# A change to a kernel

A Trainium2 kernel in raw Bass. Each change is traced through the code before it is run; then its result is given, and at the end why.

## The inputs

From the reference program:

~~~python
kernel_name = 'mk_flamingo_gated_d2_seqx_r4_4f5c08'
~~~

The reference program's inputs, by name, type and shape:

~~~text
x: float32 [8, 100, 256]
ctx_1024: float32 [8, 361, 256]
g_xattn: float32 [2]
g_ffn: float32 [2]
L0_xattn_w_ref: float32 [256, 512]
L0_xattn_b_ref: float32 [512]
L0_xattn_w_attn: float32 [256, 768]
L0_xattn_b_attn: float32 [768]
L0_xattn_w_proj: float32 [256, 256]
L0_xattn_b_proj: float32 [256]
L0_ffn_clip_x: float32 [1]
L0_ffn_clip_down: float32 [1]
L0_ffn_w_gate: float32 [704, 256]
L0_ffn_w_up: float32 [704, 256]
L0_ffn_w_down: float32 [256, 704]
L1_xattn_w_q: float32 [256, 256]
L1_xattn_b_q: float32 [256]
L1_xattn_w_k: float32 [256, 256]
L1_xattn_b_k: float32 [256]
L1_xattn_w_v: float32 [256, 256]
L1_xattn_b_v: float32 [256]
L1_xattn_w_o: float32 [256, 256]
L1_xattn_b_o: float32 [256]
L1_ffn_gate_w: float32 [256, 8]
L1_ffn_gate_b: float32 [8]
L1_ffn_w1: float32 [8, 256, 1024]
L1_ffn_b1: float32 [8, 1024]
L1_ffn_w2: float32 [8, 1024, 256]
L1_ffn_b2: float32 [8, 256]
~~~

## The kernel

This version passes the check below. Parts that the changes do not touch are left out, as marked.

~~~python
from contextlib import ExitStack
import concourse.bass as bass
from concourse import mybir
ALU = mybir.AluOpType
ACT = mybir.ActivationFunctionType
F32 = mybir.dt.float32
F16 = mybir.dt.float16
I32 = mybir.dt.int32
U8 = mybir.dt.uint8
X = mybir.AxisListType.X
XY = mybir.AxisListType.XY
P = 128
WS = 16.0
MAGIC = 12582912.0
EPS = 1e-5
QMAX = 127.0
BIG = 1e30
def flamingo(nc, x, ctx_seq, g_xattn, g_ffn,
# ... lines 19 to 22 left out
    B, T, D = x.shape
    TC = ctx_seq.shape[1]
    NT = B * T
    H = 16
    DH = D // H
    KC = D // P
    NTILE = -(-NT // P)
# ... lines 30 to 35 left out
    E = w1.shape[0]
    DF = w1.shape[2]
    FC = DF // P
# ... lines 39 to 41 left out
    KROWS = 4 * DH
    IROW = 96
    KX = IROW + H
# ... lines 45 to 47 left out
    HM = H // 2
# ... lines 49 to 54 left out
    of = out.rearrange("b t d -> (b t) d")
    q_dram = nc.dram_tensor("q_scratch", (H, 2, DH, NT), F16, kind="Internal").ap()
# ... lines 57 to 60 left out
    with top:
        def sb(name, shape, dt=F32, es=top):
            return es.enter_context(nc.sbuf_tensor(name, shape, dt))
        def sem(name):
            return top.enter_context(nc.semaphore(name))
# ... lines 66 to 71 left out
        xr = sb("xr", [P, NTILE, D])
        xn = sb("xn", [P, NTILE, D])
# ... lines 74 to 78 left out
        mv = sb("mv", [P, NTILE, 2])
        veps = sb("veps", [P, NTILE])
        rstd = sb("rstd", [P, NTILE])
        mhalf = sb("mhalf", [P, NTILE])
# ... lines 83 to 119 left out
        in_first = region(150176, 212960)
        in_ffn = region(171008, 201856)
# ... lines 122 to 127 stand in the diff
        s_wr = [sem(f"raw_weights_loaded{k}") for k in range(4)]
        s_const = sem("constants_made")
        s_zero = sem("values_padding_cleared")
        s_tanh = sem("gates_through_tanh")
# ... lines 132 to 137 stand in the diff
        s_wd = sem("wide_product_done")
        s_wh = sem("wide_high_half_done")
        s_wf = sem("wide_tile_freed")
# ... lines 141 to 157 left out
        s_nm = sem("max_rows_laid")
        s_nd = sem("maxima_turned")
# ... lines 160 to 165 stand in the diff
        s_vl = sem("second_values_staged")
        s_vc = [sem(f"second_values_laid{p}") for p in range(2)]
        s_out = sem("output_written")
        def split3(pe, out_ap, lh, ll, rh, rl, first, last):
# ... lines 170 to 193 stand in the diff
                    pe.wait_ge(s_xn, k * NTILE + t + 1)
                last = nc.tensor.transpose(wide[n % 4][:, t0:t0 + tn], xn[0:tn, t, kc * P:(kc + 1) * P],
                                           ident[0:tn, 0:tn])
            last.then_inc(s_wd, 1)
        def project_T(pe, n, wh, wl, mb):
            for t0, t1 in ((0, WIDE0), (WIDE0, NT)):
                for kc in range(KC):
                    last = split3(pe, wide[n % 4][:, t0:t1], wh[:, kc, mb * P:(mb + 1) * P],
                                  wl[:, kc, mb * P:(mb + 1) * P], xTh[:, kc, t0:t1], xTl[:, kc, t0:t1],
                                  kc == 0, kc == KC - 1)
            last.then_inc(s_wd, 1)
        def wide_hi(act, n, dst, bias=None):
            act.wait_ge(s_wd, n + 1)
            src = wide[n % 4][:, 0:NT]
            if bias is None:
                nc.scalar.activation(dst, src, ACT.Copy).then_inc(s_wh, 1)
            else:
                nc.scalar.activation(dst, src, ACT.Identity, bias=bias).then_inc(s_wh, 1)
        def wide_lo(dve, n, hi, dst, bias=None, nh=None):
            dve.wait_ge(s_wh, (n if nh is None else nh) + 1)
            src = wide[n % 4][:, 0:NT]
            if bias is None:
                nc.vector.tensor_tensor(dst, src, hi, ALU.subtract).then_inc(s_wf, 1)
            else:
                nc.vector.scalar_tensor_tensor(out=dst, in0=src, scalar=bias, in1=hi, op0=ALU.add,
                                               op1=ALU.subtract).then_inc(s_wf, 1)
        step = [0]
        def dve_bias_in(dve, l):
            nc.vector.tensor_scalar(bpr[:, l, :], bpr[:, l, :], tg[:, l:l + 1], None, ALU.mult).then_inc(s_dve, 1)
            step[0] += 1
            dve.wait_ge(s_dve, step[0])
# ... lines 225 to 227 left out
            dve.wait_ge(s_dve, step[0])
# ... lines 229 to 231 left out
        KS = [KSa[0:KX, p] for p in range(2)]
# ... lines 233 to 240 left out
        qh = in_first("qh", [P, KC, NT], F16)
        ql = in_first("ql", [P, KC, NT], F16)
# ... lines 243 to 248 left out
        qh1, ql1 = (xna[:, m * NT:(m + 1) * NT].bitcast(F16).rearrange("p (k n) -> p k n", k=KC) for m in range(2))
# ... lines 250 to 328 left out
        def pe_SM(pe, j, o, h, layer, smn):
            p = o % 2
            if h % HM == 0:
                loads = 6 * (j + o // 2 + 1) if layer == 0 else 6 * (B // 2) + 2 * (j + o // 2 + 1)
                pe.wait_ge(s_ks[p][h // HM], 16 * loads)
# ... lines 334 to 435 left out
        def dve_lo_T(dve, j, o, kc, n, nh):
            p = o % 2
            dve.wait_ge(s_mh, nh + 1)
            nc.vector.tensor_tensor(cTl[p][:, kc, :], misc[TB[kc]][:, 0:TC], cTh[p][:, kc, :],
                                    ALU.subtract).then_inc(s_mf, 1)
        def dve_lo_K(dve, j, o, k, n, nh):
            p, l, mb = o % 2, k // 2, k % 2
            dve.wait_ge(s_mh, nh + 1)
            nc.vector.scalar_tensor_tensor(out=kc_[l][p][:, mb, 1, :], in0=misc[KB[k]][:, 0:TC],
                                           scalar=bcol[:, 2 + l, mb:mb + 1], in1=kc_[l][p][:, mb, 0, :],
                                           op0=ALU.add, op1=ALU.subtract).then_inc(s_mf, 1)
# ... lines 447 to 454 left out
        def dve_max(dve, j, o, h, layer, smn):
            p = o % 2
            dve.wait_ge(s_smd, 2 * H * j + H * o + h + smn + 1)
            if layer == 0:
                dve.sem_inc(s_rb, 1)
# ... lines 460 to 464 left out
        def dve_norm(dve, j, o, bsum):
# ... lines 466 to 470 left out
            nc.vector.tensor_tensor(aall[:, bass.ds(2 * j + o, 1), :].rearrange("p a (h d) -> p (a h) d", h=H),
                                    pv[:, :, 0:DH], rden[:, :].unsqueeze(2).to_broadcast([T, H, DH]),
                                    ALU.mult).then_inc(s_nrm, 1)
# ... lines 474 to 477 left out
        def sp_ctx(sp, j, o):
            p = o % 2
            b = 2 * j + o
            src = ctx_seq[bass.ds(b, 1), :, :].rearrange("a t d -> (a t) d")
# ... lines 482 to 490 stand in the diff
                             ).then_inc(s_qw, 16)
        def sp_keys_out(sp, j, o, l):
            p = o % 2
            for mb in range(KC):
                sp.dma_start(k_dram[l][bass.ds(2 * j + o, 1), mb * HM:(mb + 1) * HM, :, :, :].rearrange(
                    "b h d s t -> (b h d) (s t)"), kc_[l][p][:, mb, :, :].rearrange("p s t -> p (s t)")
                    ).then_inc(s_kw[l][p], 16)
        def sp_queries_in(sp, j, o, mb):
            hs = slice(mb * HM, (mb + 1) * HM)
            src = q_dram[hs, :, :, bass.ds((2 * j + o) * T, T)].rearrange("h a d t -> (a d) h t")
            for s_ in range(2):
                sp.dma_start(QS[o % 2][s_:KROWS:2, hs, :], src).then_inc(s_ks[o % 2][mb], 16)
        def sp_keys_in(sp, j, o, hs, dst, dram, own, done):
            b = 2 * j + o
            if own:
                src = dram[hs, :, :, bass.ds(b * T, T)].rearrange("h d s t -> (d s) h t")
            else:
                src = dram[bass.ds(b, 1), hs].rearrange("b h d s t -> (d s) (b h) t")
            for a in range(2):
                sp.dma_start(dst[a * 2 * DH:(a + 1) * 2 * DH, hs, :], src).then_inc(done, 16)
        def sp_stack0(sp, j, o, mb, written=None, count=0):
# ... lines 512 to 514 left out
            if written is not None:
                sp.wait_ge(written, count)
            sp_keys_in(sp, j, o, hs, KS[p][0:KROWS, :, T:S0], k_dram[0], False, s_ks[p][mb])
        def sp_keys1(sp, j, o, g):
            p, hs = o % 2, slice(g * HG, (g + 1) * HG)
            sp_keys_in(sp, j, o, hs, KS[p][0:KROWS, :, 0:TC], k_dram[1], False, s_kg[p][g])
        with nc.Block() as block:
            @block.sync
            def _(sp):
                sp.dma_start(xr[:, 0:FULL, :], xf[0:FULL * P, :].rearrange("(t p) d -> p t d", p=P)).then_inc(s_x, 16)
                sp.wait_ge(s_pad, 1)
                sp.dma_start(xr[0:LAST, FULL, :], xf[FULL * P:NT, :]).then_inc(s_x, 16)
# ... lines 527 to 530 left out
                for m, w in enumerate((w_k, w_v, w_q, w_o)):
                    sp.dma_start(r_l1[m], w.rearrange("(k p) n -> p k n", p=P)).then_inc(s_wr[2], 16)
# ... lines 533 to 539 stand in the diff
                sp.wait_ge(s_mf, 2)
                sp_ctx(sp, 0, 2)
                sp.wait_ge(s_mf, 4)
                sp_keys_out(sp, 0, 0, 0)
                sp.wait_ge(s_qw, 16 * 8)
# ... lines 545 to 559 left out
                def block_weights_in(dst, src):
                    sp.dma_start(dst[:, 0:NIB - 1, :], src[0:FI, :].rearrange("(i p) d -> p i d", p=P)).then_inc(s_fw, 16)
                    sp.dma_start(dst[0:LASTI, NIB - 1, :], src[FI:NI, :]).then_inc(s_fw, 16)
                def round0(j, u, ctx, keys, nxt, weights=False):
                    n0 = MISC0 + MISCR * (2 * j + u)
                    p = u % 2
                    if ctx or weights:
                        sp.wait_ge(s_mf, n0 + 2)
# ... lines 568 to 571 left out
                    if keys:
                        sp.wait_ge(s_mf, n0 + NK0[1] + 1)
# ... lines 574 to 579 left out
                        sp.wait_ge(s_mf, n0 + NK0[3] + 1)
# ... lines 581 to 583 left out
                    if nxt:
                        sp.wait_ge(s_mf, n0 + (NW0 if keys else 2) + 1)
# ... lines 586 to 599 left out
            def _(pool):
                nc.gpsimd.memset(xr[:, FULL, :], 0.0).then_inc(s_pad, 1)
# ... lines 602 to 620 left out
                pool.wait_ge(s_xn, NTILE)
                for p in range(2):
# ... lines 623 to 628 stand in the diff
                pool.wait_ge(s_zero, 1)
                pool.wait_ge(s_wf, 8)
                own_values(0, 0)
                def masks(j, u, nxt):
                    for g in range(H // HG):
# ... lines 634 to 637 left out
                        pool.sem_inc(s_mb, 1)
# ... lines 639 to 649 left out
            def _(act):
                for k, (dst, src) in enumerate((
# ... lines 652 to 659 left out
                    act.dma_start(dst, src, allow_slow_non_contiguous=k <= 4).then_inc(s_bias, 16)
# ... lines 661 to 668 left out
                for dst, src in (
# ... lines 670 to 675 left out
                    act.dma_start(dst, src).then_inc(s_small, 16)
# ... lines 677 to 701 left out
                act.wait_ge(s_wf, 10)
# ... lines 703 to 740 left out
            def _(pe):
# ... lines 742 to 745 left out
                pe.wait_ge(s_wf, 2)
                for mb in range(KC):
                    project_T(pe, 2 + mb, wah, wal, mb)
                for mb in range(KC):
                    pe.wait_ge(s_wf, 4 + mb - 3)
                    project_T(pe, 4 + mb, wah, wal, KC + mb)
                for n in range(2):
                    pe.wait_ge(s_wf, 6 + n - 3)
# ... lines 754 to 761 left out
                for n in range(2):
                    pe.wait_ge(s_wf, 8 + n - 3)
# ... lines 764 to 771 left out
                pe.wait_ge(s_wf, 10)
                for o in range(2):
                    n0 = 6 * o
                    for kc in range(KC):
                        pe_T(pe, 0, o, kc, n0 + kc)
# ... lines 777 to 782 stand in the diff
                        pe_SM(pe, 0, 0, h, 0, 0)
                pe_N(pe, 0, 0, 0, 15)
                def turning(k):
# ... lines 786 to 792 left out
                    for i, ib in enumerate(ibs):
# ... lines 794 to 802 left out
                def round0(j, u, keys, nxt, first=False, weights=False):
                    n0 = MISC0 + MISCR * (2 * j + u)
# ... lines 805 to 838 left out
            def _(dve):
                for p in range(2):
# ... lines 841 to 847 stand in the diff
                nc.vector.tensor_scalar(bcol[:, :, :], bcol[:, :, :], WS, None, ALU.mult).then_inc(s_biasp, 1)
                dve.wait_ge(s_wh8, 1)
                nc.vector.scalar_tensor_tensor(out=wal[:, :, :], in0=r_attn, scalar=WS, in1=wah[:, :, :],
# ... lines 851 to 857 stand in the diff
                for mb in range(KC):
                    wide_lo(dve, 4 + mb, skh[:, mb, :], skl[:, mb, :], bcol[:, 1, mb:mb + 1])
# ... lines 860 to 866 stand in the diff
                                     (wpl[:, 0, :, :], r_proj, wph[:, 0, :, :])):
                    last = nc.vector.scalar_tensor_tensor(out=dst, in0=src, scalar=WS, in1=hi, op0=ALU.mult,
                                                          op1=ALU.subtract)
                last.then_inc(s_split, 1)
                for n in range(2):
# ... lines 872 to 877 left out
                    last.then_inc(s_wf, 1)
                for n, dsts in ((8, ((w1kh[:, 0], w1kl[:, 0]), (wvh[:, :, 1], wvl[:, :, 1]))),
                                (9, ((w1kh[:, 1], w1kl[:, 1]), (wph[:, 1], wpl[:, 1])))):
                    dve.wait_ge(s_wh, n + 1 - 2)
                    for i, (hi, lo) in enumerate(dsts):
                        last = nc.vector.scalar_tensor_tensor(
                            out=lo, in0=wide[n % 4][:, 512 * i:512 * i + 512].rearrange("p (k n) -> p k n", k=KC),
                            scalar=WS, in1=hi, op0=ALU.mult, op1=ALU.subtract)
                    last.then_inc(s_wf, 1)
                dve.wait_ge(s_zero, 1)
                for p in range(2):
                    nc.vector.memset(Vc[p][:, :, :, DH:VW], WS)
# ... lines 890 to 896 stand in the diff
                    for k in range(4):
                        dve_lo_K(dve, 0, o, k, 6 * o + 2 + k, 6 * o + 2 + k)
# ... lines 899 to 916 left out
                def round0(j, u, keys, nxt, first=False, weights=False):
                    i = 2 * j + u
                    n0 = MISC0 + MISCR * i
# ... lines 920 to 949 left out
                nc.vector.tensor_scalar(wm[:, :], wm[:, :], 1.0 / QMAX, None, ALU.mult).then_inc(s_fm, 1)
# ... lines 951 to 953 left out
                for ib in range(NIB):
                    n = P if ib < NIB - 1 else LASTI
                    nc.vector.tensor_scalar(rg[0:n, ib, :], rg[0:n, ib, :], winv[0:n, ib:ib + 1], magic[0:n, 0:1],
                                            ALU.mult, ALU.add).then_inc(s_fg, 1)
# ... lines 958 to 973 left out
        PLAN = (["a0", "a1", "p0", "p1", "sd", "xm", "xb", "x0", "x1"]
# ... lines 975 to 977 left out
        U = {name: 10 + k for k, name in enumerate(PLAN)}
# ... lines 979 to 983 left out
        def pe_free(pe, name):
            pe.wait_ge(s_wf, U[name] - 3)
# ... lines 986 to 991 left out
        def act_attT(act, kc, name):
            act.wait_ge(s_wd, U[name] + 1)
            src = W(name).rearrange("p (a n) -> p a n", a=2)[:, :, 0:4 * T]
            nc.scalar.activation(aTh[:, kc, :].rearrange("p (a n) -> p a n", a=2), src, ACT.Copy).then_inc(s_wh, 1)
        def dve_attT(dve, kc, name):
            dve.wait_ge(s_wh, UH[name] + 1)
            src = W(name).rearrange("p (a n) -> p a n", a=2)[:, :, 0:4 * T]
            nc.vector.tensor_tensor(aTl[:, kc, :].rearrange("p (a n) -> p a n", a=2), src,
                                    aTh[:, kc, :].rearrange("p (a n) -> p a n", a=2), ALU.subtract).then_inc(s_wf, 1)
        def pe_out_proj(pe, l, names):
            for t, (t0, tn) in enumerate(TT):
# ... lines 1003 to 1005 left out
                for kc in range(KC):
                    last = split3(pe, W(names[t // 4])[0:tn, o0:o0 + D], aTh[:, kc, t0:t0 + tn],
                                  aTl[:, kc, t0:t0 + tn], wph[:, l, kc, :], wpl[:, l, kc, :], kc == 0, kc == KC - 1)
# ... lines 1009 to 1012 left out
        def dve_residual(dve, names, scalar):
            for name, rows, t0, t1 in tile_groups(*names):
                dve.wait_ge(s_wd, U[name] + 1)
                o0 = (t0 % 4) * D
                ins = nc.vector.scalar_tensor_tensor(
                    out=xr[0:rows, t0:t1, :], in0=W(name)[0:rows, o0:o0 + (t1 - t0) * D].rearrange(
                        "p (t d) -> p t d", d=D), scalar=scalar[0:rows, :], in1=xr[0:rows, t0:t1, :],
                    op0=ALU.mult, op1=ALU.add)
# ... lines 1021 to 1026 stand in the diff
                    dve.wait_ge(s_dve, step[0])
        def pe_max_bcast(pe, nm_, nb_, k):
            pe.wait_ge(s_am, k)
            pe_free(pe, nm_)
            nc.tensor.transpose(W(nm_)[0:1, 0:P], small[:, 2:3], ident[:, :]).then_inc(s_wd, 1)
            pe.wait_ge(s_wf, U[nm_] + 1)
            nc.tensor.matmul(W(nb_)[:, 0:1], ones[0:1, :], row1[:, :], start=True, stop=True).then_inc(s_wd, 1)
        def dve_max_bcast(dve, nm_, nb_, clip, col):
            dve.wait_ge(s_wd, U[nm_] + 1)
            nc.vector.tensor_reduce(row1[:, :], W(nm_)[0:1, 0:P], X, ALU.max).then_inc(s_wf, 1)
            dve.wait_ge(s_wd, U[nb_] + 1)
            nc.vector.tensor_scalar(small[:, col:col + 1], W(nb_)[:, 0:1], clip, None, ALU.mult).then_inc(s_wf, 1)
            dve.wait_ge(s_wf, U[nb_] + 1)
            nc.vector.reciprocal(small[:, col + 1:col + 2], small[:, col:col + 1]).then_inc(s_dve, 1)
            step[0] += 1
            dve.wait_ge(s_dve, step[0])
# ... lines 1043 to 1057 left out
        with nc.Block() as block:
            @block.gpsimd
            def _(pool):
                pool_rstd(pool, 1)
            @block.scalar
            def _(act):
# ... lines 1064 to 1067 left out
                for ib in range(NIB):
                    n = P if ib < NIB - 1 else LASTI
                    act.wait_ge(s_wd, U[f"gate{ib}"] + 1)
                    if ib >= 2:
                        act.wait_ge(s_wf, U[f"up{ib - 2}"] + 1)
# ... lines 1073 to 1080 left out
            def _(pe):
# ... lines 1082 to 1084 left out
                pe.wait_ge(s_wf, U["a1"] + 1)
# ... lines 1086 to 1097 left out
                pe.wait_ge(s_wf, U["x1"] + 1)
# ... lines 1099 to 1121 left out
            def _(dve):
                def link(ins):
                    ins.then_inc(s_dve, 1)
                    step[0] += 1
                    dve.wait_ge(s_dve, step[0])
                link(nc.vector.memset(small[:, :], 0.0))
                dve.wait_ge(s_b1t, 1)
                nc.vector.tensor_scalar(b1c[:, :, :].rearrange("p e f -> p (e f)"), b1T, WS, None, ALU.mult)
                for kc in range(KC):
                    dve_attT(dve, kc, f"a{kc}")
                for k in range(KC):
                    last = nc.vector.tensor_scalar(dgd[:, k, :], ident[:, :], wm[:, 2 * NIB + k:2 * NIB + k + 1], None,
# ... lines 1134 to 1140 stand in the diff
                                        ).then_inc(s_am, 1)
                dve.wait_ge(s_wd, U["sd"] + 1)
                nc.vector.tensor_copy(sdb[:, :], W("sd")[:, 0:D]).then_inc(s_wf, 1)
                dve_max_bcast(dve, "xm", "xb", clipt[:, 0:1], 4)
                link(nc.vector.tensor_scalar(xn[:, :, :], xn[:, :, :], small[:, 5:6], MAGIC, ALU.mult, ALU.add))
                nc.vector.tensor_scalar(xn[:, :, :], xn[:, :, :], MAGIC + QMAX, MAGIC - QMAX - 1.0, ALU.min, ALU.max
                                        ).then_inc(s_xq, 1)
                nc.vector.tensor_scalar(fac[:, 0:2, :].rearrange("p m i -> p (m i)"), wm[:, 0:2 * NIB], small[:, 4:5],
                                        None, ALU.mult).then_inc(s_sc, 1)
                dve.wait_ge(s_sc, 1)
                for kc in range(KC):
                    dve.wait_ge(s_wd, U[f"x{kc}"] + 1)
                    nc.vector.tensor_scalar(xTh[:, kc, :], W(f"x{kc}")[:, 0:NT], -MAGIC, None, ALU.add).then_inc(s_wf, 1)
                link(nc.vector.memset(hmx[:, :], 0.0))
                for ib in range(NIB + 1):
                    if ib < NIB:
                        n = P if ib < NIB - 1 else LASTI
                        dve.wait_ge(s_th, ib + 1)
                        dve.wait_ge(s_wd, U[f"up{ib}"] + 1)
                        nc.vector.scalar_tensor_tensor(out=hid[0:n, ib, :], in0=W(f"up{ib}")[0:n, 0:NT],
                                                       scalar=fac[0:n, 1, ib:ib + 1], in1=th[ib % 2][0:n, :],
                                                       op0=ALU.mult, op1=ALU.mult).then_inc(s_wf, 2)
                    if ib > 0:
                        i = ib - 1
                        n = P if i < NIB - 1 else LASTI
                        dve.wait_ge(s_wf, U[f"up{i}"] + 1)
# ... lines 1167 to 1178 left out
                for name, rows, t0, t1 in tile_groups("y0", "y1"):
                    dve.wait_ge(s_wd, U[name] + 1)
# ... lines 1181 to 1184 left out
                    if t1 in (4, NTILE):
                        ins.then_inc(s_wf, 1)
                        dve.wait_ge(s_wf, U[name] + 1)
# ... lines 1188 to 1199 left out
        QB = 16 * 8
# ... lines 1201 to 1212 left out
        NWS = 2 * E
        LATE = 2 * (E - 3)
# ... lines 1215 to 1219 left out
        NS = (2 * NT + E * (P - 1)) // P
# ... lines 1221 to 1228 left out
        def pool_step_load(pool, n):
# ... lines 1230 to 1236 left out
            else:
                e = E - 1 - (n - 1) // 2
                if n % 2 == 1:
                    src, dst = w1[e].rearrange("(k p) n -> p k n", p=P), stg[1].rearrange("p (k n) -> p k n", k=KC)
                else:
                    src, dst = w2[e].rearrange("(f p) n -> p f n", p=P), stg[0].rearrange("p (f n) -> p f n", f=FC)
                pool.dma_start(dst, src).then_inc(s_ws[n % 2], 16)
        def pool_biases_low(pool):
            pool.wait_ge(s_whi, 1)
            nc.gpsimd.tensor_scalar(b2p[0:2, :], b2p[0:2, :], rsel[0:2, :], None, ALU.mult).then_inc(s_cr, 1)
            pool.wait_ge(s_cr, 3)
            nc.gpsimd.tensor_tensor(b2p[0:2, :], stg[0][0:2, :], b2p[0:2, :], ALU.subtract).then_inc(s_b2, 1)
# ... lines 1249 to 1264 left out
        def dve_step_low(dve, e, m, n, raw):
            dve.wait_ge(s_whi, n + 1)
            dve.sem_inc(s_lb, 1)
            hi, lo = (split_half(e, m, r) for r in range(2))
            nc.vector.scalar_tensor_tensor(out=lo, in0=in_blocks(raw, m), scalar=WS, in1=hi, op0=ALU.mult,
                                           op1=ALU.subtract).then_inc(s_wlo, 1)
# ... lines 1271 to 1281 left out
        def pool_late_load(pool, n):
            raw, loaded, _ = late_raw(n)
            if n == LATE + 1:
                pool.wait_ge(s_wlo, LATE - 1)
            elif n == LATE + 4:
                pool.wait_ge(s_wd, U["o_a1"] + 1)
# ... lines 1288 to 1304 left out
        with nc.Block() as block:
            @block.sync
            def _(sp):
# ... lines 1308 to 1320 stand in the diff
                    i = 2 * j + u
                    if nxt:
# ... lines 1323 to 1325 left out
                    if keys:
                        for g in range(H // HG):
                            sp.wait_ge(s_std, STN + NST1 * i + 3 * (g + 1))
                            sp_keys1(sp, j, u + 2, g)
                            if g % 2 == 1:
                                sp_queries_in(sp, j, u + 2, g // 2)
# ... lines 1332 to 1336 left out
            def _(pool):
# ... lines 1338 to 1362 left out
                pool.wait_ge(s_wd, U["q1"] + 1)
# ... lines 1364 to 1374 left out
            def _(act):
                nc.scalar.activation(gts[:, 1:2], gts[:, 1:2], ACT.Exp)
                for kc in range(KC):
# ... lines 1378 to 1383 stand in the diff
                nc.scalar.activation(stg[0][0:2, :], stg[0][0:2, :], ACT.Copy, scale=WS).then_inc(s_whi, 1)
                for q in range(2):
# ... lines 1386 to 1388 left out
                def round1(j, o, first, nxt, e, m, full):
                    for t in range(NST1):
# ... lines 1391 to 1393 left out
                        if t in HIT1:
                            act_step_part(act, e, m, full, HIT1.index(t))
# ... lines 1396 to 1405 left out
            def _(pe):
                def unread():
                    nc.tensor.matmul(misc[1], qh1[:, 0, 0:P], qh1[:, 0, 0:512], start=True, stop=True)
                for kc in range(KC):
                    pe_free(pe, f"q_x{kc}")
                    transpose_rows(pe, U[f"q_x{kc}"], kc, 2)
                pe.wait_ge(s_wf, U["q_x1"] + 1)
                for mb in range(KC):
# ... lines 1414 to 1420 stand in the diff
                pe_N(pe, 0, 0, SMN, None)
                def round1(j, o, first, nxt):
                    h = 0
                    for t in range(NST1):
# ... lines 1425 to 1431 left out
                        if nxt:
                            for _ in range(SMH1[t]):
# ... lines 1434 to 1437 left out
                        if t in PVT1:
                            pe_PV(pe, j, o, PVT1.index(t), 1, STN, NBN)
# ... lines 1440 to 1443 left out
                round1(B // 2 - 1, 1, False, False)
                pe_PV(pe, B // 2 - 1, 1, H // HG - 1, 1, STN, NBN)
# ... lines 1446 to 1452 stand in the diff
                for mb in range(KC):
                    wide_lo(dve, U[f"q{mb}"], qh1[:, mb, :], ql1[:, mb, :], bcol[:, 4, mb:mb + 1], UH[f"q{mb}"])
# ... lines 1455 to 1477 left out
        ew = in_moe("tile_weights_ready", [1, NS], I32)
# ... lines 1479 to 1501 left out
        both = over_aT(NTILE * E, F16)
# ... lines 1503 to 1508 left out
        ohp = brp[:, 0:NP_ * NS].rearrange("p (i a) -> p i a", i=NP_)
        emp = brp[:, NP_ * NS:NP_ * NS + NS * E].rearrange("p (a b) -> p a b", a=NS)
        ezp = brp[:, NP_ * NS + NS * E:NP_ * NS + NS * E + NS]
# ... lines 1512 to 1516 left out
        sls = PS[:, 7, 0:3 * NS].rearrange("p (j a) -> p j a", j=3)
# ... lines 1518 to 1523 left out
        s_xh = sem("rows_high_halves_made")
        s_xl = sem("rows_low_halves_made")
# ... lines 1526 to 1532 stand in the diff
        s_sl = sem("slots_filled")
        s_ix = sem("slot_tokens_made")
        s_em = sem("tile_experts_made")
        s_cs = sem("slot_shares_made")
# ... lines 1537 to 1545 left out
        s_yh = sem("expert_product_high_part_shared_out")
        s_ys = sem("expert_product_shared_out")
        HF = FC // 2
# ... lines 1549 to 1555 stand in the diff
                sp.dma_start(x_dram[NT:NT + P, :], zrow[:, :, :].rearrange("p l d -> p (l d)")).then_inc(s_xw, 16)
                sp.wait_ge(s_xl, 1)
                sp.dma_start(x_dram[0:4 * P, :].rearrange("(t p) d -> p t d", p=P),
# ... lines 1559 to 1567 left out
            def _(pool):
                for n in range(LATE + 1, LATE + 4):
# ... lines 1570 to 1578 left out
                for i, (t0, t1) in enumerate(((0, 4), (4, NTILE))):
                    pool.wait_ge(s_xh, i + 1)
                    nc.gpsimd.tensor_tensor(xhl[:, t0:t1, 1, :], xn[:, t0:t1, :], xhl[:, t0:t1, 0, :],
                                            ALU.subtract).then_inc(s_xl, 1)
# ... lines 1583 to 1605 left out
                pool.wait_ge(s_out, 16 * NS)
            @block.scalar
            def _(act):
                def act_step(act, n):
                    raw, loaded, count = late_raw(n)
                    act.wait_ge(loaded, count)
# ... lines 1612 to 1619 left out
                for i, (t0, t1) in enumerate(((0, 4), (4, NTILE))):
                    act.wait_ge(s_xn, 3 * NTILE + t1)
                    nc.scalar.activation(xhl[:, t0:t1, 0, :], xn[:, t0:t1, :], ACT.Copy).then_inc(s_xh, 1)
                act.wait_ge(s_wd, U["m_x0"] + 1)
# ... lines 1624 to 1649 left out
                act.wait_ge(s_cs, 1)
# ... lines 1651 to 1659 left out
            def _(pe):
                for kc in range(KC):
                    pe_attT(pe, kc, f"o_a{kc}")
                pe.wait_ge(s_wf, U["o_a1"] + 1)
# ... lines 1664 to 1669 left out
                pe.wait_ge(s_wf, U["o_p1"] + 1)
# ... lines 1671 to 1690 left out
                def turn(a):
                    pe.wait_ge(s_xg[a % 3], 16 * (a // 3 + 1))
                    if a >= 1:
                        pe.wait_ge(s_th, a)
                        pe.wait_ge(s_tl, a)
                    for l in range(2):
                        for kc in range(KC):
                            last = nc.tensor.matmul(TB_[l][:, kc, :], xg[a % 3][:, l, kc * P:(kc + 1) * P], id16,
                                                    start=(kc == 0), stop=(kc == KC - 1), skip_group_check=True)
                    last.then_inc(s_tT, 1)
# ... lines 1701 to 1704 left out
                def hidden(a, ready, behind_all=False):
# ... lines 1706 to 1709 left out
                    pe.wait_ge(s_wlo, NWS if behind_all else ready)
# ... lines 1711 to 1720 left out
                def outcome(a, ready):
# ... lines 1722 to 1730 left out
                    nc.tensor.matmul(YB_[a % 2][:, 0:D], k2, b2p[:, bass.ds((NWS - ready) * (D // 2), D)], start=False,
                                     stop=True, skip_group_check=True).then_inc(s_yd, 1)
                pe.wait_ge(s_em, 1)
# ... lines 1734 to 1749 stand in the diff
                        turn(a + 2)
                    if a + 1 < NS:
                        hidden(a + 1, er[a + 1], True)
                    outcome(a, er[a])
            @block.vector
            def _(dve):
                def link(ins):
                    ins.then_inc(s_dve, 1)
                    step[0] += 1
                    dve.wait_ge(s_dve, step[0])
                def dve_step(dve, n):
                    dve_step_low(dve, *step_of(n), n, late_raw(n)[0])
# ... lines 1762 to 1773 stand in the diff
                    dve_step(dve, n)
                dve.wait_ge(s_lgd, 1)
                for rows, t0, t1 in ((P, 0, FULL), (LAST, FULL, NTILE)):
                    ins = nc.vector.tensor_tensor(
                        lg[0:rows, t0:t1, :], W("rt")[0:rows, t0 * E:t1 * E].rearrange("p (t e) -> p t e", e=E),
                        gbr[0:rows, :].unsqueeze(1).to_broadcast([rows, t1 - t0, E]), ALU.add)
# ... lines 1780 to 1782 left out
                nc.vector.tensor_tensor(lg[:, :, :], lg[:, :, :], red[:, :].unsqueeze(2).to_broadcast(bc),
                                        ALU.subtract).then_inc(s_lg, 1)
# ... lines 1785 to 1789 left out
                link(nc.vector.tensor_tensor(sc[:, :, :], sc[:, :, :], red[:, :].unsqueeze(2).to_broadcast(bc), ALU.mult))
# ... lines 1791 to 1845 left out
                nc.vector.tensor_scalar(ew[0:1, :], emf, -2.0, float(NWS), ALU.mult, ALU.add).then_inc(s_em, 1)
# ... lines 1847 to 1852 left out
                nc.vector.tensor_scalar(csl[:, :], csl[:, :], 1.0 / (16384.0 * WS * WS), None, ALU.mult
                                        ).then_inc(s_cs, 1)
                dve.wait_ge(s_em, 1)
                ex = []
                def expert_in(a):
                    _, v = nc.values_load_multi_w_load_instructions(
# ... lines 1859 to 1875 left out
                def lows(a, i):
# ... lines 1877 to 1879 left out
                    fs = slice(i * HF, (i + 1) * HF)
                    nc.vector.scalar_tensor_tensor(out=hl[a % 2][:, fs, :], in0=rr[a % 2][:, fs, :], scalar=0.0,
# ... lines 1882 to 1890 stand in the diff
                    nc.vector.scalar_tensor_tensor(out=ysb[a % 2], in0=YB_[a % 2][:, D:2 * D], scalar=csl[:, a:a + 1],
                                                   in1=ysb[a % 2], op0=ALU.mult, op1=ALU.add).then_inc(s_ys, 1)
                for a in range(NS):
# ... lines 1894 to 1899 left out
                    if a + 2 < NS:
                        turned(a + 2)
                    if a + 1 < NS:
                        expert_in(a + 1)
                share_out(NS - 1)
# ... lines 1905 to 1925 left out
~~~

## The check

Each version is built for the chip and then run in the instruction-level simulator with its race detector on. The run must end, and the outputs must be finite and agree with the reference within bounds. A version can fail by a data race, a semaphore race, a deadlock, NaN or inf, wrong values, a read of memory that it has not written, or a refusal by the build. The simulator fills memory that was never written with NaN and refuses most reads of bytes that still belong to an earlier tile. The race detector takes semaphore waits and drains, with what follows from them, as order. Queue order serves between TensorE's matmuls and transposes, except in the row-tile case below; on another engine it does not order a compute instruction's write after an earlier compute instruction's read, whatever the distance. It also counts as data races, when nothing orders them, two engines on one PSUM bank and 32-partition quadrant, reads included; two matmuls from different row tiles of one tiling mode into one bank and quadrant; and two Pool instructions in which different Q7 cores both read or both write the same 16 partitions, the cores being counted from each operand's start partition. A wait on an engine's compute instruction covers its earlier compute instructions. Most reads of SBUF or PSUM bytes last written under another tensor's name are refused, padding included.

## Change 1, to the kernel above

~~~diff
--- before.py
+++ after.py
@@ -122,6 +122,7 @@
         assert nc.sbuf_base <= 60096
         s_x = sem("x_loaded")
         s_pad = sem("padding_cleared")
+        s_kz = sem("key_stacks_cleared")
         s_bias = sem("biases_loaded")
         s_small = sem("small_inputs_loaded")
         s_biasp = sem("biases_scaled")
@@ -132,6 +133,7 @@
         s_dve = sem("vector_step")
         s_var = sem("variances_taken")
         s_rstd = sem("rstd_made")
+        s_rs = sem("residual_added")
         s_xn = sem("rows_normalised")
         s_wh8 = sem("raw_weights_high_half")
         s_split = sem("weights_split")
@@ -160,6 +162,7 @@
         s_kg = [[sem(f"group_loaded{p}{g}") for g in range(H // HG)] for p in range(2)]
         s_kw = [[sem(f"k{l}_written{p}") for p in range(2)] for l in range(2)]
         s_qw = sem("queries_written")
+        s_qw1 = sem("second_queries_other_half_written")
         s_kr = sem("head_rows_laid")
         s_dl = sem("head_rows_begun")
         s_v1w = [sem(f"v1_written{p}") for p in range(2)]
@@ -170,24 +173,28 @@
             nc.tensor.matmul(out_ap, lh, rh, start=first, stop=False)
             nc.tensor.matmul(out_ap, lh, rl, start=False, stop=False)
             return nc.tensor.matmul(out_ap, ll, rh, start=False, stop=last)
-        def layernorm_stats(dve):
-            for t in range(NTILE):
+        LNG = ((0, 4), (4, NTILE))
+        def layernorm_stats(dve, i):
+            t0, t1 = LNG[i]
+            for t in range(t0, t1):
                 nc.vector.bn_stats(stats[:, t, :], xr[:, t, :]).then_inc(s_dve, 1)
-            step[0] += NTILE
+            step[0] += t1 - t0
             dve.wait_ge(s_dve, step[0])
-            for t in range(NTILE):
+            for t in range(t0, t1):
                 nc.vector.bn_aggr(mv[:, t, :], stats[:, t, :]).then_inc(s_dve, 1)
-            step[0] += NTILE
+            step[0] += t1 - t0
             dve.wait_ge(s_dve, step[0])
-            nc.vector.tensor_scalar(veps[:, :], mv[:, :, 1], EPS, None, ALU.add).then_inc(s_var, 1)
+            nc.vector.tensor_scalar(veps[:, t0:t1], mv[:, t0:t1, 1], EPS, None, ALU.add).then_inc(s_var, 1)
         def layernorm_rows(dve, k):
-            dve.wait_ge(s_rstd, k + 1)
-            for t in range(NTILE):
-                nc.vector.tensor_scalar(xn[:, t, :], xr[:, t, :], mv[:, t, 0:1], rstd[:, t:t + 1],
-                                        ALU.subtract, ALU.mult).then_inc(s_xn, 1)
+            for i, (t0, t1) in enumerate(LNG):
+                dve.wait_ge(s_rstd, 2 * k + i + 1)
+                for t in range(t0, t1):
+                    nc.vector.tensor_scalar(xn[:, t, :], xr[:, t, :], mv[:, t, 0:1], rstd[:, t:t + 1],
+                                            ALU.subtract, ALU.mult).then_inc(s_xn, 1)
         def pool_rstd(pool, k):
-            pool.wait_ge(s_var, k + 1)
-            nc.gpsimd.tensor_tensor(rstd[:, :], veps[:, :], mhalf[:, :], ALU.pow).then_inc(s_rstd, 1)
+            for i, (t0, t1) in enumerate(LNG):
+                pool.wait_ge(s_var, 2 * k + i + 1)
+                nc.gpsimd.tensor_tensor(rstd[:, t0:t1], veps[:, t0:t1], mhalf[:, t0:t1], ALU.pow).then_inc(s_rstd, 1)
         def transpose_rows(pe, n, kc, k=None):
             for t, (t0, tn) in enumerate(TT):
                 if k is not None:
@@ -482,9 +489,9 @@
             sp.dma_start(cn[p][:, 0, :], src[0:CH, :]).then_inc(s_ctx[p], 16)
             sp.dma_start(cn[p][0:CSZ[1], 1:3, :], src[CH:TC, :].rearrange("(c t) d -> t c d", c=2)
                          ).then_inc(s_ctx[p], 16)
-        def sp_queries_out(sp, halves, mb):
+        def sp_queries_out(sp, halves, mb, written):
             for a, src in enumerate(halves):
-                sp.dma_start(q_dram[mb * HM:(mb + 1) * HM, a, :, :], src[:, mb, :]).then_inc(s_qw, 16)
+                sp.dma_start(q_dram[mb * HM:(mb + 1) * HM, a, :, :], src[:, mb, :]).then_inc(written, 16)
         def sp_own_keys_out(sp, halves, mb):
             for a, src in enumerate(halves):
                 sp.dma_start(sk_dram[mb * HM:(mb + 1) * HM, :, a, :].rearrange("h d t -> (h d) t"), src[:, mb, :]
@@ -533,7 +540,7 @@
                 sp_ctx(sp, 0, 1)
                 for mb in range(KC):
                     sp.wait_ge(s_wf, 3 + mb)
-                    sp_queries_out(sp, (qh, ql), mb)
+                    sp_queries_out(sp, (qh, ql), mb, s_qw)
                 for mb in range(KC):
                     sp.wait_ge(s_wf, 5 + mb)
                     sp_own_keys_out(sp, (skh, skl), mb)
@@ -623,6 +630,11 @@
                     nc.gpsimd.memset(Vc[p][:, :, :, :], 0.0)
                     last = nc.gpsimd.memset(VSB[p][:, :, :], 0.0)
                 last.then_inc(s_zero, 1)
+                pool.wait_ge(s_zero, 1)
+                nc.gpsimd.memset(KS[0][KROWS:IROW, HM:H, :], 0.0)
+                nc.gpsimd.memset(KS[1][KROWS:IROW, 0:HM, :], 0.0)
+                nc.gpsimd.memset(KS[1][KROWS:IROW, HM:H, :], 0.0).then_inc(s_kz, 1)
+                pool.wait_ge(s_kz, 1)
                 def own_values(b, p):
                     nc.gpsimd.tensor_copy(VSB[p][:, :, 0:VW], Vs[:, bass.ds(b, 1), :, :].rearrange("p a h v -> p (a h) v")
                                           ).then_inc(s_vsb[p], 1)
@@ -777,6 +789,7 @@
                     for k in range(4):
                         pe_K(pe, 0, o, k, n0 + 2 + k, n0 + 1)
                 pe.wait_ge(s_kr, 2)
+                pe.wait_ge(s_kz, 1)
                 for c in range(3):
                     pe_V(pe, 0, 0, c, 12 + c, 12 + c if c == 2 else None)
                     for h in range(SM0[c], SM0[c + 1]):
@@ -841,7 +854,8 @@
                     nc.vector.memset(QS[p][KROWS:IROW, :, :], 0.0)
                 nc.vector.memset(KS[0][KROWS:IROW, 0:HM, :], 0.0)
                 dve.wait_ge(s_x, 32)
-                layernorm_stats(dve)
+                layernorm_stats(dve, 0)
+                layernorm_stats(dve, 1)
                 layernorm_rows(dve, 0)
                 dve.wait_ge(s_bias, 16 * 8)
                 nc.vector.tensor_scalar(brow[:, :, :], brow[:, :, :], WS, None, ALU.mult)
@@ -851,7 +865,6 @@
                                                op0=ALU.mult, op1=ALU.subtract).then_inc(s_split, 1)
                 for kc in range(KC):
                     wide_lo(dve, kc, xTh[:, kc, :], xTl[:, kc, :])
-                nc.vector.memset(KS[0][KROWS:IROW, HM:H, :], 0.0)
                 dve.wait_ge(s_biasp, 1)
                 for mb in range(KC):
                     wide_lo(dve, 2 + mb, qh[:, mb, :], ql[:, mb, :], bcol[:, 0, mb:mb + 1])
@@ -860,7 +873,6 @@
                 for p in range(2):
                     nc.vector.memset(V1s[p][:, :, :, DH:VW], WS)
                 nc.vector.memset(Vs[:, :, :, DH:VW], WS)
-                nc.vector.memset(KS[1][KROWS:IROW, 0:HM, :], 0.0)
                 dve.wait_ge(s_wh8, 2)
                 for dst, src, hi in ((wrl[:, :, :], r_ref[:, :, 0:D], wrh[:, :, :]),
                                      (wvl[:, :, 0, :], r_ref[:, :, D:2 * D], wvh[:, :, 0, :]),
@@ -890,7 +902,6 @@
                 dve.wait_ge(s_tanh, 1)
                 nc.vector.tensor_scalar(tgs[:, :], tg[:, :], 1.0 / WS, None, ALU.mult)
                 nc.vector.tensor_scalar(clipt[:, :], clipt[:, :], 1.0, 0.5 / QMAX, ALU.add, ALU.mult)
-                nc.vector.memset(KS[1][KROWS:IROW, HM:H, :], 0.0)
                 for o in range(2):
                     for kc in range(KC):
                         dve_lo_T(dve, 0, o, kc, 6 * o + kc, 6 * o + kc)
@@ -1021,6 +1032,9 @@
                 if t1 in (4, NTILE):
                     ins.then_inc(s_wf, 1)
                     dve.wait_ge(s_wf, U[name] + 1)
+                    if t1 == NTILE:
+                        dve.sem_inc(s_rs, 1)
+                    layernorm_stats(dve, LNG.index((0, 4) if t1 == 4 else (4, NTILE)))
                 else:
                     ins.then_inc(s_dve, 1)
                     step[0] += 1
@@ -1134,7 +1148,6 @@
                                                    ALU.mult)
                 last.then_inc(s_fm, 1)
                 dve_residual(dve, ("p0", "p1"), tgs[:, 0:1])
-                layernorm_stats(dve)
                 layernorm_rows(dve, 1)
                 dve.wait_ge(s_xn, 2 * NTILE)
                 nc.vector.tensor_reduce(small[:, 2:3], xn[:, :, :], XY, ALU.max, apply_absolute_value=True
@@ -1308,13 +1321,14 @@
                 for o in range(2):
                     for g in range(H // HG):
                         sp_keys1(sp, 0, o, g)
+                sp.wait_ge(s_wf, U["q0"] + 1)
+                sp_queries_out(sp, (qh1, ql1), 0, s_qw)
+                sp.wait_ge(s_qw, QB + 16 * 2)
+                sp_queries_in(sp, 0, 0, 0)
+                sp.wait_ge(s_qw1, 16 * 2)
+                sp_queries_in(sp, 0, 0, 1)
                 for mb in range(KC):
-                    sp.wait_ge(s_wf, U[f"q{mb}"] + 1)
-                    sp_queries_out(sp, (qh1, ql1), mb)
-                sp.wait_ge(s_qw, QB + 16 * 4)
-                for o in range(2):
-                    for mb in range(KC):
-                        sp_queries_in(sp, 0, o, mb)
+                    sp_queries_in(sp, 0, 1, mb)
                 sp.dma_start(vst[:, :, :].rearrange("p a v -> p (a v)"), v1_dram[0]).then_inc(s_vl, 16)
                 def round1(j, u, keys, nxt):
                     p = u % 2
@@ -1378,6 +1392,9 @@
                     wide_hi(act, U[f"q_x{kc}"], xTh[:, kc, :])
                 for mb in range(KC):
                     wide_hi(act, U[f"q{mb}"], qh1[:, mb, :], bcol[:, 4, mb:mb + 1])
+                act.wait_ge(s_wf, U["q1"] + 1)
+                for a, half in enumerate((qh1, ql1)):
+                    act.dma_start(q_dram[HM:H, a, :, :], half[:, 1, :]).then_inc(s_qw1, 16)
                 act.wait_ge(s_vz, 1)
                 act.wait_ge(s_ws[0], 16)
                 nc.scalar.activation(b2p[0:2, :], stg[0][0:2, :], ACT.Copy, scale=WS)
@@ -1414,7 +1431,7 @@
                     pe_free(pe, f"q{mb}")
                     project_T(pe, U[f"q{mb}"], w1kh[:, 1], w1kl[:, 1], mb)
                 pe.wait_ge(s_wf, U["q1"] + 1)
-                for _ in range(46):
+                for _ in range(24):
                     unread()
                 for h in range(H):
                     pe_SM(pe, 0, 0, h, 1, SMN)
@@ -1446,7 +1463,8 @@
                 pe_turn(pe, B // 2 - 1, 1, NBN)
             @block.vector
             def _(dve):
-                layernorm_stats(dve)
+                layernorm_stats(dve, 0)
+                layernorm_stats(dve, 1)
                 layernorm_rows(dve, 2)
                 for kc in range(KC):
                     wide_lo(dve, U[f"q_x{kc}"], xTh[:, kc, :], xTl[:, kc, :], None, UH[f"q_x{kc}"])
@@ -1526,7 +1544,6 @@
         s_zr = sem("zero_rows_made")
         s_xw = sem("rows_written")
         s_oi = sem("output_rows_begun")
-        s_rs = sem("residual_added")
         s_mk = sem("routes_marked")
         s_pf = sem("routes_counted")
         s_oh = sem("slots_marked")
@@ -1549,7 +1566,7 @@
         with nc.Block() as block:
             @block.sync
             def _(sp):
-                sp.wait_ge(s_rs, 1)
+                sp.wait_ge(s_rs, 2)
                 sp.dma_start(of[0:FULL * P, :].rearrange("(t p) d -> p t d", p=P), xr[:, 0:FULL, :]).then_inc(s_oi, 16)
                 sp.dma_start(of[FULL * P:NT, :], xr[0:LAST, FULL, :]).then_inc(s_oi, 16)
                 sp.wait_ge(s_zr, 1)
@@ -1734,16 +1751,17 @@
                 _, v = nc.values_load_multi_w_load_instructions(
                     ew[0:1, 0:2], engines=[mybir.EngineType.PE], min_val=NWS - 2 * (E - 1), max_val=NWS)
                 er = list(v)
-                pe.wait_ge(s_cs, 1)
-                turn(0)
-                turn(1)
+                for n0, n1, a in ((2, 13, 0), (13, NS, 1)):
+                    _, v = nc.values_load_multi_w_load_instructions(
+                        ew[0:1, n0:n1], engines=[mybir.EngineType.PE], min_val=NWS - 2 * (E - 1), max_val=NWS,
+                        skip_runtime_bounds_check_because="NWS less twice a count of 0 to E - 1 comparisons")
+                    er.extend(v)
+                    if a == 0:
+                        pe.wait_ge(s_cs, 1)
+                    turn(a)
                 hidden(0, er[0])
                 turn(2)
                 hidden(1, er[1])
-                _, v = nc.values_load_multi_w_load_instructions(
-                    ew[0:1, 2:NS], engines=[mybir.EngineType.PE], min_val=NWS - 2 * (E - 1), max_val=NWS,
-                    skip_runtime_bounds_check_because="NWS less twice a count of 0 to E - 1 comparisons")
-                er.extend(v)
                 outcome(0, er[0])
                 for a in range(1, NS):
                     if a + 2 < NS:
@@ -1762,12 +1780,10 @@
                 for kc in range(KC):
                     dve_attT(dve, kc, f"o_a{kc}")
                 dve_step(dve, LATE)
-                dve_step(dve, LATE + 1)
                 dve_residual(dve, ("o_p0", "o_p1"), tgs[:, 1:2])
-                dve.sem_inc(s_rs, 1)
-                layernorm_stats(dve)
                 layernorm_rows(dve, 3)
                 link(nc.vector.memset(lg[:, :, :], 0.0))
+                dve_step(dve, LATE + 1)
                 dve.wait_ge(s_wd, U["m_x1"] + 1)
                 nc.vector.tensor_copy(xT32[:, 1, :], W("m_x1")[:, 0:NT]).then_inc(s_xd, 1)
                 for n in range(LATE + 2, LATE + 4):
@@ -1882,9 +1898,9 @@
                                                    in1=hh[a % 2][:, fs, :], op0=ALU.max, op1=ALU.subtract
                                                    ).then_inc(s_hl, 1)
                 turned(0)
+                dve_step(dve, LATE + 5)
                 turned(1)
-                for n in range(LATE + 5, LATE + 7):
-                    dve_step(dve, n)
+                dve_step(dve, LATE + 6)
                 dve.wait_ge(s_wlo, NWS)
                 def share_out(a):
                     dve.wait_ge(s_yh, a + 1)
~~~

### Trace

1. The diff in order.
- New semaphores are `s_kz` and `s_qw1`. `s_rs` moves from the last stage to the top.
- `layernorm_stats(dve, i)`, `layernorm_rows` and `pool_rstd` split into tile groups `LNG = ((0, 4), (4, NTILE))`. They touch `stats`, `mv`, `veps`, `rstd`, `s_dve`, `s_var`, `s_rstd`.
- `sp_queries_out` takes its semaphore. The layer 0 call passes `s_qw`.
- Three `KS[..][KROWS:IROW, ...]` memsets move from Vector to Pool, with `s_kz`. PE gains `pe.wait_ge(s_kz, 1)`.
- `dve_residual` now raises `s_rs` and runs the statistics per group. The separate calls after p0/p1 and o_p0/o_p1 go.
- Second-layer queries: SP writes half 0, ACT writes half 1 under `s_qw1`, and loads start earlier. `unread()` runs 24 times, not 46.
- SP waits `s_rs` >= 2. PE loads `ew` in pieces 0:2, 2:13, 13:NS. `dve_step` for LATE+1 and LATE+5 changes place.

2. Do the `s_var` and `s_rstd` counts agree? Statistics run for k=0 (two calls), k=1 (inside `dve_residual` on p0/p1), k=2 (two calls) and k=3 (inside `dve_residual` on o_p0/o_p1). Each round adds 2 to `s_var`. `pool_rstd` waits 2k+1 and 2k+2, so 1,2 at k=0, 3,4 at k=1 and 7,8 at k=3. Rows wait for the same numbers on `s_rstd`. Any wait beyond these would need an omitted user of either semaphore. None is printed.

3. Can a group of the next round overwrite what the last one reads? `rstd[:, 0:4]` is written by Pool after `s_var` 2k+1. Vector raises that after its earlier rows, and a wait covers earlier instructions. `veps[:, 0:4]` of round k+1 is written after Vector has waited for `s_rstd` 2k+2, so Pool's reads are over. `mv` is rewritten by `bn_aggr` only after the `s_dve` wait on `bn_stats`, and that wait covers the older row operations. `stats` is rewritten long after waits on the `bn_aggr` that read it. Within one round, Pool's 0:4 and Vector's 4:NTILE are different bytes. These orders rest on semaphores.

4. Does the new `layernorm_stats` inside `dve_residual` read finished rows? For t1=4 the instruction has `then_inc(s_wf, 1)` and `dve.wait_ge(s_wf, U[name] + 1)` stands before the statistics. A middle group ending at FULL takes the else branch with an `s_dve` wait. The last group ends at NTILE and waits for `s_wf`. Then group (4, NTILE) is complete. Padding rows of the last tile were set by `nc.gpsimd.memset(xr[:, FULL, :], 0.0)` and are still readable. `step[0]` grows by 4 and 4, then by NTILE-4 twice, matching the increments. Order and count hold.

5. `s_rs`: `dve.sem_inc(s_rs, 1)` is a sequencer operation, which by itself would not show completion. The `s_wf` wait just before it has seen the final residual write, and earlier groups were waited too. It gives 1 after p1 and 2 after o_p1. SP waits for 2, so the output DMA sees the second residual. A wait for 1 would have been met early, but none is printed.

6. Pool memsets of KS. KROWS = 4*DH and IROW = 96. Is there a Q7 core conflict, since cores count from the operand's start partition? The preceding full memsets of `Vc` and `VSB` put other cores on those partitions. `pool.wait_ge(s_zero, 1)` follows `last.then_inc(s_zero, 1)`, which separates them. The three KS memsets have the same start and count, hence the same cores. `pool.wait_ge(s_kz, 1)` separates them from `own_values`. Pool writing SBUF zeros is legal.

7. Readers of those rows: the first is `pe_SM(pe, 0, 0, h, 0, 0)`, behind `pe.wait_ge(s_kz, 1)`. All three memsets are covered, KS[1] included. DMAs into KS name rows 0:KROWS only, so bytes are disjoint. The head rows begin at IROW. Vector keeps `KS[0][KROWS:IROW, 0:HM, :]`, other columns. Might the old late positions have guarded raw weights lying under `KSa`? The allocation of `KSa` and the raw views is omitted and cannot be tested. Cycle: Pool needs `s_xn` = NTILE, which Vector raises without Pool's later work. No printed line makes Vector wait for `s_kz`.

8. Second-layer queries, half 0: SP waits for `U["q0"]+1`. Vector's `wide_lo` waited for ACT's high half, so qh1 and ql1 [:,0] are finished. Two DMAs bring `s_qw` from 128 to 160 = QB+32, and only then does `sp_queries_in(sp, 0, 0, 0)` read `q_dram[0:HM]`. No other printed increment can fill that wait.

9. Half 1: ACT waits for `U["q1"]+1`, then two DMAs of 16 on `s_qw1`, and SP waits for 32 before reading `q_dram[HM:H]`. The Trainium skill's DMA page says only the full count means landed, and the full counts are waited for. Both halves are then settled for o=1. `s_ks[p][mb]` gets 32 per pair, which matches `2 * (j + o // 2 + 1)` loads. Old layer 0 reads of `q_dram` ended before PE finished layer 0, through `s_ks`. A later reuse of `xna` by `layernorm_rows(3)` lies behind SP's `s_qw1` wait and the `s_ks` PE needs. An omitted wait for `s_qw` at QB+64 would hang, but no such line is printed.

10. `unread()` writes only `misc[1]` on PE ahead of work guarded by `s_ks`. The count matters for time only.

11. `ew` pieces: 2 + 11 + (NS-13) = NS values, extended in order, so `er[a]` keeps its meaning if NS > 13. NS = (2*NT + E*127)//128, which is 20 with NT = 800 and E = 8. All loads follow `pe.wait_ge(s_em, 1)`. Live registers reach the same total as before.

12. Can PE and Vector lock up? Vector runs `turned(0)`, then LATE+5. PE's `turn(1)` needs `s_th` and `s_tl` at 1, both available after turn 0. PE then does `hidden(0)`, which waits on `s_wlo`. Vector reaches LATE+5 if ACT raises `s_whi`. ACT can make half 1 after `turn(1)`, which does not need Vector's `turned(1)`. No cycle shows.

13. LATE+1 after `layernorm_rows(3)`: Pool's loads LATE+1 to LATE+3 precede its later work. LATE+1 waits for `s_wlo` LATE-1, already reached. The chain goes on at LATE+4 with `s_wd`. So a printed wait for Vector's LATE+1 does not block `pool_rstd(3)`. Steps still run in ascending order, hence `s_wlo` counts stay true. Whether the raw buffer of LATE+1 shares bytes with `xhl`, or ACT waits for `s_lb`, is in omitted lines.

14. Weighing: every printed order closes. The riskiest new access is Pool's KS memset, closed by the `s_zero` and `s_kz` waits and PE's `s_kz` wait. Next is the moved LATE+1 step. Two more semaphores cannot be counted against the 256 on the core, of which some are reserved. The forecast is a pass, with remaining doubt over overlaid memory.

Verdict before the run: it passes the check (chance of passing: 73 in 100).

### Result

The version passed the check. It also gave the right result on a Trainium2 chip.

## Why change 1 passed

A near version failed with a data race:

~~~text
RaceCondition: Serialization hazard (Pool instruction with Q7 core 4 writing SBUF partitions 64-79 then Pool instruction with Q7 core 0 writing SBUF partitions 64-79): the earlier instruction is Pool instruction #24 and engine Pool is only synchronized with Pool instructions through #20 when the current instruction issues; two Q7 cores both reading, or both writing, the same 16 SBUF partitions at the same time can corrupt data and hang the Pool engine (seen on trn2 hardware). Make the Pool engine wait for the earlier instruction's completion before it issues the current one.
Earlier instruction:
[cut]
~~~

From that version to this one:

~~~diff
--- before.py
+++ after.py
@@ -631,7 +631,9 @@
                     last = nc.gpsimd.memset(VSB[p][:, :, :], 0.0)
                 last.then_inc(s_zero, 1)
+                pool.wait_ge(s_zero, 1)
                 nc.gpsimd.memset(KS[0][KROWS:IROW, HM:H, :], 0.0)
                 nc.gpsimd.memset(KS[1][KROWS:IROW, 0:HM, :], 0.0)
                 nc.gpsimd.memset(KS[1][KROWS:IROW, HM:H, :], 0.0).then_inc(s_kz, 1)
+                pool.wait_ge(s_kz, 1)
                 def own_values(b, p):
                     nc.gpsimd.tensor_copy(VSB[p][:, :, 0:VW], Vs[:, bass.ds(b, 1), :, :].rearrange("p a h v -> p (a h) v")
~~~

The easiest place to break is the three `KS[..][KROWS:IROW, ...]` memsets moved to Pool. Their operands start at partition KROWS, which the message indicates is 64, so Q7 core 0 writes 64-79. The `Vc` and `VSB` memsets before them start at partition 0, so core 4 writes those same partitions. Queue order does not hold one core back for another.

`pool.wait_ge(s_zero, 1)` follows `last.then_inc(s_zero, 1)` on the last `VSB` memset, and a wait on that instruction covers the earlier ones. The near version lacks it: the message puts core 4's write in Pool instruction #24, with Pool synchronized only through #20. The pair is likely the last `VSB` memset and the first `KS` memset.

`pool.wait_ge(s_kz, 1)` closes the same hazard on the other side, before `own_values` copies into `VSB` from partition 0. The later `s_zero` wait would not cover the KS memsets, since that increment comes before them. A version with only this second wait missing was not run. On Vector the memsets had no Q7 cores.

The message states the rule. The Trainium skill's GPSIMD page adds that consecutive Pool instructions are no barrier between cores.

The trace in hindsight. Step 6 decided it: it gave the two start partitions different cores, then named both waits that part them. Recounted: the waits on `s_var` are 1 and 2 at k=0 and 7 and 8 at k=3; `s_qw` reaches 128 + 32 = 160; the `ew` pieces are 2 + 11 + (NS - 13) = NS.

Steps 7, 9 and 13 left doubts on omitted lines: memory under `KSa`, a possible `s_qw` wait at QB+64, and the raw buffer of LATE+1. The pass settles these as to failure in the runs made, on simulator and chip. Step 9's end of the layer 0 reads, step 11's "Live registers" and step 13's "already reached" also rested on omitted lines or on a guess.

To carry over. When a memset moves to Pool, compare its start partition with those of the Pool instructions before and after it; where different Q7 cores write the same 16 partitions, look for a wait on the earlier one's completion.
